# A change to a kernel

A Trainium2 kernel in raw Bass. Each change is traced through the code before it is run; then its result is given, and at the end why.

## The inputs

From the reference program:

~~~python
kernel_name = 'mk_pixart_resid_d1_seqx_r2_b1ee68'
~~~

The reference program's inputs, by name, type and shape:

~~~text
x: float32 [4, 1024, 512]
ctx_1024: float32 [4, 64, 512]
condB_tau: float32 [4]
fside_BxS2_0: float32 [4, 64]
L0_xcond_Wq: float32 [512, 512]
L0_xcond_bq: float32 [512]
L0_xcond_Wk: float32 [512, 512]
L0_xcond_bk: float32 [512]
L0_xcond_Wv: float32 [512, 512]
L0_xcond_bv: float32 [512]
L0_xcond_Wo: float32 [512, 512]
L0_xcond_bo: float32 [512]
L0_ffn_gate_w: float32 [8, 512]
L0_ffn_up_w: float32 [8, 512, 512]
L0_ffn_up_b: float32 [8, 512]
L0_ffn_down_w: float32 [8, 512, 512]
L0_ffn_down_b: float32 [8, 512]
L0_ffn_sh_up_w: float32 [512, 512]
L0_ffn_sh_up_b: float32 [512]
L0_ffn_sh_down_w: float32 [512, 512]
L0_ffn_sh_down_b: float32 [512]
~~~

## The kernel

This version passes the check below. Parts that the changes do not touch are left out, as marked.

~~~python
from contextlib import ExitStack
import numpy as np
import concourse.bass as bass
from concourse import mybir
F32 = mybir.dt.float32
F16 = mybir.dt.float16
BF16 = mybir.dt.bfloat16
I32 = mybir.dt.int32
ALU = mybir.AluOpType
ACT = mybir.ActivationFunctionType
AX = mybir.AxisListType
P = 128
B, S, D, H, SK = 4, 1024, 512, 16, 64
DK = D // H
KB = D // P
TOKENS = B * S
TILES = TOKENS // P
TB = S // P
PAIRS = H // 2
QUADS = H // 4
VW = 2 * DK + 2
E = 8
PLACES = E + 1
TOPK = 2
SB = 2 * P
SLOTS = (TOKENS * TOPK + E * (SB - 1)) // SB
PADS = (SLOTS * SB - TOKENS * TOPK) // P
WSCALE = 16.0
EPS = 1e-5
EARLY = 4
META = 24
ROW = D + META
XROW = 2 * D
HI, LO = 0, 1
PRODUCTS = ((HI, HI), (HI, LO), (LO, HI))
def build_program(nc, x, ctxT, tau, delta, wqT, wkT, wvT, woT, bq, bk, bv, bo,
                  gateT, ffn_w, up_b, down_b, out):
    ctx = ExitStack()
    with ctx:
        def sb(name, shape, dt=F32):
            return ctx.enter_context(nc.sbuf_tensor(name, shape, dt))
        def sem(name):
            return ctx.enter_context(nc.semaphore(name))
        xrows = nc.dram_tensor("xrows", [TILES, P, XROW], F32).ap()
        sorted_rows = nc.dram_tensor("sorted_rows", [SLOTS * SB, ROW], F32).ap()
# ... lines 46 to 52 left out
        def cut(tensor, key, words, dt=F32):
# ... lines 54 to 62 left out
        zero_row = keep(ROW)
        logits = keep(TILES * E).rearrange("p (t e) -> p t e", e=E)
        slot_place = keep(SLOTS, I32)
        pad_pos = keep(PADS, I32)
# ... lines 67 to 81 left out
        rden = keep(H)
        ones3 = keep(P // 2, BF16)[0:3, :]
        cuts["att"] = ATT0
        def att(words, dt=F32):
            return cut(arena, "att", words, dt)
        wq = att(KB * D, F16).rearrange("p (h k n) -> p h k n", h=2, k=KB)
        wo = att(KB * D, F16).rearrange("p (h k n) -> p h k n", h=2, k=KB)
        kblk = att(B * QUADS * 4 * SK).rearrange("p (b g n) -> p b g n", b=B, g=QUADS)
        vblk = att(B * PAIRS * VW, F16).rearrange("p (h b r n) -> p h b r n", h=2, b=B, r=PAIRS)
        delta3 = att(B * SK // 2, BF16)[0:3, :].rearrange("p (b n) -> p b n", b=B)
        bo_b = att(D)
        shb_b = att(D)
        xT = att(2 * KB * S // 2, F16).rearrange("p (h k t) -> p h k t", h=2, k=KB)
        qT = att(2 * KB * 4 * P).rearrange("p (i k t) -> p i k t", i=2, k=KB)
        xin = att(2 * D).rearrange("p (i n) -> p i n", i=2)
        xn1 = att(2 * D).rearrange("p (i n) -> p i n", i=2)
        xhl = att(2 * D, F16).rearrange("p (i h n) -> p i h n", i=2, h=2)
        x_first = arena[:, cuts["att"]:cuts["att"] + TB * D].rearrange("p (t n) -> p t n", t=TB)
        prob = att(2 * H * SK).rearrange("p (i n) -> p i n", i=2)
        phl = att(2 * H * SK, F16).rearrange("p (i h n) -> p i h n", i=2, h=2)
# ... lines 102 to 108 stand in the diff
        xn2 = att(D)
        nT = att(D, F16).rearrange("p (h k t) -> p h k t", h=2, k=KB)
        wstage = att(2 * D).rearrange("p (i n) -> p i n", i=2)
        assert cuts["att"] <= ARENA, cuts["att"]
# ... lines 113 to 123 left out
        v_f = pro(B * D).rearrange("p (b r n) -> p b r n", b=B, r=PAIRS)
# ... lines 125 to 134 left out
        assert cuts["pro"] <= ATT0
# ... lines 136 to 141 left out
        cuts["routed"] = cuts["ffn"]
        def routed(words, dt=F32):
            return cut(arena, "routed", words, dt)
        slot_meta = routed(NMETA * 2 * META).rearrange("p (i u n) -> p i u n", i=NMETA, u=2)
        wbias = routed(2 * D).rearrange("p (u n) -> p u n", u=2)
# ... lines 147 to 153 stand in the diff
        estage = ffn(2 * D).rearrange("p (i n) -> p i n", i=2)
        sc_rows = ffn(NROW * RBUF).rearrange("p (i n) -> p i n", i=NROW)
        eT = ffn(2 * D, F16).rearrange("p (i h k t) -> p i h k t", i=2, h=2, k=KB)
# ... lines 157 to 164 left out
        assert cuts["ffn"] <= ARENA, cuts["ffn"]
        def parts(row):
            return row[:, 0:D].bitcast(F16).rearrange("p (h n) -> p h n", h=2)
        psum = ctx.enter_context(nc.psum_tensor("psum", [P, 8, 512], F32))
        scores_ps = psum[:, 0:2, :].rearrange("p a n -> p (a n)")
# ... lines 170 to 175 stand in the diff
        proj_ps = psum[:, 7, :]
        first_q_ps = (proj_ps, psum[:, 5, :])
        eturn16_ps = [psum[:, 0 + i, :].bitcast(F16).rearrange("p (h k t) -> p h k t", h=2, k=KB) for i in range(2)]
# ... lines 179 to 181 left out
        sdown_ps = [psum[:, 6 + u, :] for u in range(2)]
        def s2(name):
            return [sem(f"{name}0"), sem(f"{name}1")]
        ident_cleared, id_ready, consts_ready = sem("ident_cleared"), sem("id_ready"), sem("consts_ready")
        tau_loaded = sem("tau_loaded")
        v_loaded, wo_split = sem("v_loaded"), sem("wo_split")
        kv_loaded, q_loaded, small_loaded, o_loaded = (
            sem("kv_loaded"), sem("q_loaded"), sem("small_loaded"), sem("o_loaded"))
        ctx2_ready, k_mm, k_read, kblk_ready, v_mm, v_read = (
            sem("ctx2_ready"), sem("k_mm"), sem("k_read"), sem("kblk_ready"), sem("v_mm"), sem("v_read"))
        vblk_ready, pro_dve, w_scaled, w_hi_ready, w_split, tau_ready, delta_ready, cleared = (
            sem("vblk_ready"), sem("pro_dve"), sem("w_scaled"), sem("w_hi_ready"), sem("w_split"),
            sem("tau_ready"), sem("delta_ready"), sem("cleared"))
        first_loaded = s2("first_loaded")
        first_stats, first_mv, first_log, first_guess, first_steps, first_rstd = (
            sem("first_stats"), sem("first_mv"), sem("first_log"), sem("first_guess"), sem("first_steps"),
            sem("first_rstd"))
        trash_zeroed = sem("trash_zeroed")
        xin_loaded = s2("xin_loaded")
        ln1_stats, ln1_mv, ln1_rstd, ln1_done = sem("ln1_stats"), sem("ln1_mv"), sem("ln1_rstd"), sem("ln1_done")
        ln1_guess, ln1_steps, ln2_guess, ln2_steps, ln1_log, ln2_log = (
            sem("ln1_guess"), sem("ln1_steps"), sem("ln2_guess"), sem("ln2_steps"), sem("ln1_log"), sem("ln2_log"))
        xhi_done, xlo_done, xturn_done, xT_ready = sem("xhi_done"), sem("xlo_done"), sem("xturn_done"), sem("xT_ready")
        q_mm, q_ready = sem("q_mm"), sem("q_ready")
        scores_done, max_done, sub_done, exp_done, plo_done = (
            sem("scores_done"), sem("max_done"), sem("sub_done"), sem("exp_done"), sem("plo_done"))
        pturn_done, pT_ready, att_done, rden_done, norm_done = (
            sem("pturn_done"), sem("pT_ready"), sem("att_done"), sem("rden_done"), sem("norm_done"))
        ohi_done, olo_done, oturn_done, oT_ready, proj_done = (
            sem("ohi_done"), sem("olo_done"), sem("oturn_done"), sem("oT_ready"), sem("proj_done"))
        xres_loaded = s2("xres_loaded")
        xres_biased, x1_done, ln2_stats, ln2_mv, ln2_rstd, ln2_done = (
            sem("xres_biased"), sem("x1_done"), sem("ln2_stats"), sem("ln2_mv"), sem("ln2_rstd"), sem("ln2_done"))
        nhi_done, nlo_done, nturn_done, nT_ready, gate_done, logits_ready = (
            sem("nhi_done"), sem("nlo_done"), sem("nturn_done"), sem("nT_ready"), sem("gate_done"), sem("logits_ready"))
        xrow_stored, xrow_ready = s2("xrow_stored"), sem("xrow_ready")
        wstage_loaded = s2("wstage_loaded")
        wst_hi, wst_split = sem("wst_hi"), sem("wst_split")
        passed = sem("passed")
        def settled(eng):
            eng.sem_inc(passed, 1)
        def tiled(b, c):
            return b * TB + c
# ... lines 225 to 236 left out
        def transposes(eng, dst, src_hi_lo, n):
            for h in range(2):
                for k in range(n):
                    last = eng.transpose(dst[:, h, k, :], src_hi_lo[:, h, k * P:(k + 1) * P], ident)
            return last
        def split_products(eng, dst, lhs, rhs):
            n = 0
            for k in range(KB):
                for a, c in PRODUCTS:
                    last = eng.matmul(dst, lhs(a, k), rhs(c, k), start=(n == 0), stop=(n == 3 * KB - 1))
# ... lines 247 to 250 left out
        with nc.Block() as block:
            @block.sync
            def _(sp):
# ... lines 254 to 289 left out
                            sp.wait_ge(xrow_ready, tiled(b, t))
                            sp.dma_start(xrows[bass.ds(tiled(b, t - 1), 1)].rearrange("o p n -> p (o n)"),
                                         xrow[:, (t - 1) % 2, :]).then_inc(xrow_stored[(t - 1) % 2], 16)
# ... lines 293 to 299 stand in the diff
                    act.wait_ge(mv_done, count)
                    y = root[:, i, 0:1]
                    act.activation(y, mv, ACT.Ln, bias=eps_c).then_inc(log_done, 1)
                    act.wait_ge(log_done, count)
                    act.activation(y, y, ACT.Exp, scale=-0.5).then_inc(done, 1)
# ... lines 305 to 313 left out
                act.dma_start(upb, up_b).then_inc(small_loaded, 16)
                act.dma_start(gate_f, gateT.rearrange("(k p) e -> p k e", p=P)).then_inc(small_loaded, 16)
                act.dma_start(bv_b, bcast_rows(bv, P)).then_inc(small_loaded, 16)
# ... lines 317 to 323 stand in the diff
                act.wait_ge(first_log, 1)
                act.activation(root0[:, 0, :], root0[:, 0, :], ACT.Exp, scale=-0.5).then_inc(first_guess, 1)
                def x_hi(m, count):
# ... lines 327 to 330 left out
                    act.activation(xhl[:, m % 2, HI, :], src, ACT.Copy).then_inc(xhi_done, 1)
# ... lines 332 to 343 left out
                def exps(i, count, pt_count=None):
# ... lines 345 to 347 left out
                    act.activation(phl[:, i, HI, :], prob[:, i, :], ACT.Exp)
# ... lines 349 to 356 left out
                for m in range(TB):
                    if m == KB:
                        act.wait_ge(small_loaded, 80)
                        act.activation(gate[:, HI], gate_f, ACT.Copy, scale=WSCALE).then_inc(w_hi_ready, 1)
                        act.wait_ge(q_loaded, 16)
                        act.activation(wq[:, HI], wq_f, ACT.Copy, scale=WSCALE).then_inc(w_hi_ready, 1)
# ... lines 363 to 371 left out
                act.activation(wo[:, HI], wo_f, ACT.Copy, scale=WSCALE)
# ... lines 373 to 376 left out
                def batch(b, first, last):
                    for t in range(TB + 2 * last):
# ... lines 379 to 391 left out
                        if there(first, last, t):
# ... lines 393 to 395 left out
                            w = weights[:, bass.ds(b, 1), t // KB, HI, t % KB, :].rearrange("p o n -> p (o n)")
# ... lines 397 to 419 left out
            def _(pool):
                pool.memset(ident, 0.0).then_inc(ident_cleared, 1)
                pool.wait_ge(ident_cleared, 1)
                pool.affine_select(out=ident, in_=ident, compare_op=ALU.not_equal, fill=1.0, base=0,
                                   pattern=[[-1, P]], channel_multiplier=1).then_inc(id_ready, 1)
                pool.iota(zero_row[:, D:D + 1].bitcast(I32), pattern=[[0, 1]], base=TOKENS,
                          channel_multiplier=1).then_inc(consts_ready, 1)
                def x_lo(m, count):
                    pool.wait_ge(xhi_done, count(1))
                    src = x_first[:, m, :] if m < TB else xn1[:, m % 2, :]
                    pool.tensor_tensor(xhl[:, m % 2, LO, :], src, xhl[:, m % 2, HI, :],
                                       ALU.subtract).then_inc(xlo_done, 1)
                def p_lo(i, count):
                    pool.wait_ge(exp_done, count)
                    pool.tensor_tensor(phl[:, i, LO, :], prob[:, i, :], phl[:, i, HI, :],
                                       ALU.subtract).then_inc(plo_done, 1)
# ... lines 436 to 442 left out
                pool.tensor_tensor(wo[:, LO], wo_f, wo[:, HI], ALU.subtract).then_inc(wo_split, 1)
                def batch(b, first, last):
                    for t in range(TB + last):
                        if there(first, last, t):
                            pool.wait_ge(xres_loaded[t % 2], b * 64 + 16 * (t // 2 + 1))
                            pool.tensor_tensor(xres[:, t % 2, :], xres[:, t % 2, :], bo_b, ALU.add
# ... lines 449 to 451 left out
                        if there(first, last, t - 1):
                            pool.wait_ge(nhi_done, tiled(b, t))
                            hl = xrow[:, (t - 1) % 2, D:].bitcast(F16)
                            pool.tensor_tensor(hl[:, D:], xn2, hl[:, 0:D], ALU.subtract).then_inc(nlo_done, 1)
                            x1 = xrow[:, (t - 1) % 2, 0:D]
                            pool.tensor_tensor(x1, x1, shb_b, ALU.add).then_inc(xrow_ready, 1)
# ... lines 458 to 461 left out
            def _(dve):
                dve.memset(zero_row[:, 0:D], 0.0).then_inc(consts_ready, 1)
                dve.memset(zero_row[:, D + 1:], 0.0).then_inc(consts_ready, 1)
                dve.memset(ones3, 1.0).then_inc(consts_ready, 1)
                dve.memset(eps_c, EPS).then_inc(consts_ready, 1)
# ... lines 467 to 470 left out
                    settled(dve)
                    dve.bn_aggr(mv1[:, m % 2, :], stat1[:, m % 2, :]).then_inc(ln1_mv, 1)
# ... lines 473 to 485 stand in the diff
                    dve.wait_ge(ln1_rstd, count)
                    dve.wait_ge(xlo_done, tile - 1)
                    dve.tensor_scalar(xn1[:, i, :], xin[:, i, :], mv1[:, i, 0:1],
                                      rstd1[:, i:i + 1], ALU.subtract, ALU.mult).then_inc(ln1_done, 1)
                def max_sub(i, count, lo_count=None):
# ... lines 491 to 496 left out
                    dve.tensor_tensor(prob[:, i, :].rearrange("p (h k) -> p h k", h=H), s3,
                                      rowmax[:, i, :].unsqueeze(2).to_broadcast([P, H, SK]),
                                      ALU.subtract).then_inc(sub_done, 1)
# ... lines 500 to 512 left out
                dve.scalar_tensor_tensor(out=term, in0=mv0[:, :, 1], scalar=EPS, in1=guess, op0=ALU.add, op1=ALU.mult
                                         ).then_inc(first_steps, 1)
                dve.wait_ge(first_steps, 1)
                dve.tensor_tensor(term, term, guess, ALU.mult).then_inc(first_steps, 1)
                dve.wait_ge(first_steps, 2)
                dve.tensor_scalar(term, term, -0.5, 1.5, ALU.mult, ALU.add).then_inc(first_steps, 1)
                dve.wait_ge(first_steps, 3)
                dve.tensor_tensor(root, term, guess, ALU.mult).then_inc(first_rstd, 1)
                dve.wait_ge(first_rstd, 1)
                for m in range(FIRST):
                    dst = x_first[:, m, :] if m < TB else xn1[:, 0, :]
                    dve.tensor_scalar(dst, first_tile(m), mv0[:, m, 0:1], root[:, m:m + 1], ALU.subtract, ALU.mult
# ... lines 525 to 531 left out
                step(dve.memset(vblk[:, :, :, :, 2 * DK:], 0.0))
                step(dve.memset(vblk[0:SK, HI, :, :, 2 * DK], WSCALE))
                step(dve.memset(vblk[SK:P, HI, :, :, 2 * DK + 1], WSCALE))
                dve.wait_ge(tau_loaded, 64)
                dve.tensor_scalar(tau_k, tau_b, float(DK) ** -0.5, None, ALU.mult).then_inc(tau_ready, 1)
                dve.wait_ge(id_ready, 1)
                step(dve.tensor_scalar(delta_f[0:3], delta_f[0:3], float(DK) ** -0.5, None, ALU.mult))
                for i in range(3):
                    step(dve.tensor_copy(delta_p[0:3], delta_f[0:3]))
                    step(dve.tensor_tensor(delta_f[0:3], delta_f[0:3], delta_p[0:3], ALU.subtract))
                    if i == 0:
                        step(dve.tensor_scalar(delta_s[0:3], delta_p[0:3], ident[0:3, 0:1], None, ALU.mult))
                    else:
                        step(dve.scalar_tensor_tensor(out=delta_s[0:3], in0=delta_p[0:3],
                                                      scalar=ident[0:3, i:i + 1], in1=delta_s[0:3],
                                                      op0=ALU.mult, op1=ALU.add))
# ... lines 548 to 551 left out
                def w_lo(dst, src, hi, n):
                    dve.wait_ge(w_hi_ready, n)
                    dve.scalar_tensor_tensor(out=dst, in0=src, scalar=WSCALE, in1=hi, op0=ALU.mult, op1=ALU.subtract
# ... lines 555 to 557 left out
                for g in range(QUADS):
                    dve.wait_ge(k_read, g + 1)
                    for j in range(4):
                        r = slice(j * DK, (j + 1) * DK)
                        ins = dve.tensor_tensor(kblk[r, :, g, j * SK:(j + 1) * SK], k_f[r, g],
                                                tau_k[r, :].unsqueeze(2).to_broadcast([DK, B, SK]), ALU.mult)
                    ins.then_inc(kblk_ready, 1)
                for b in range(B):
                    if b == 0:
                        dve.wait_ge(small_loaded, 80)
                    if b == 2:
                        w_lo(gate[:, LO], gate_f, gate[:, HI], 1)
                        w_lo(wq[:, LO], wq_f, wq[:, HI], 2)
                    dve.wait_ge(v_mm, b + 1)
                    for j in range(2):
                        r, c = slice(j * SK, (j + 1) * SK), slice(j * DK, (j + 1) * DK)
                        ins = dve.tensor_tensor(
                            v_f[r, b, :, c], psum[r, 2 + b % 2, :].rearrange("p (r n) -> p r n", r=PAIRS)[:, :, c],
                            bv_b[r].rearrange("p (r n) -> p r n", r=PAIRS)[:, :, c], ALU.add)
# ... lines 577 to 579 left out
                    hi, lo = vblk[:, HI, b, :, 0:2 * DK], vblk[:, LO, b, :, 0:2 * DK]
                    step(dve.tensor_scalar(hi, v_f[:, b], WSCALE, None, ALU.mult))
                    ins = dve.scalar_tensor_tensor(out=lo, in0=v_f[:, b], scalar=WSCALE, in1=hi,
                                                   op0=ALU.mult, op1=ALU.subtract)
# ... lines 584 to 586 left out
                def batch(b, first, last):
                    for t in range(TB + last):
                        if there(first, last, t + 1):
                            max_sub((t + 1) % 2, tiled(b, t + 2), tiled(b, t))
                        if there(first, last, t - 1):
# ... lines 592 to 596 left out
                            dve.scalar_tensor_tensor(out=x1, in0=proj_ps, scalar=1.0 / WSCALE, in1=xres[:, i, :],
                                                     op0=ALU.mult, op1=ALU.add).then_inc(x1_done, 1)
# ... lines 599 to 602 left out
                            dve.bn_aggr(mv2, stat2).then_inc(ln2_mv, 1)
                        if there(first, last, t):
                            dve.wait_ge(att_done, tiled(b, t + 1))
# ... lines 606 to 620 stand in the diff
                            if not (first and t == 1):
                                dve.wait_ge(nlo_done, tiled(b, t - 1))
                            dve.tensor_scalar(xn2, x1, mv2[:, 0:1], rstd2, ALU.subtract, ALU.mult).then_inc(ln2_done, 1)
# ... lines 624 to 626 left out
                        if there(first, last, t):
# ... lines 628 to 630 left out
                            dve.scalar_tensor_tensor(out=w[LO], in0=wstage[:, t % 2, :], scalar=WSCALE, in1=w[HI],
                                                     op0=ALU.mult, op1=ALU.subtract).then_inc(wst_split, 1)
# ... lines 633 to 636 left out
            def _(pe):
                def scores(b, col, qi):
                    for a in range(2):
# ... lines 640 to 645 left out
                        last = pe.matmul(bank, ones3, delta3[:, bass.ds(b, 1), :].to_broadcast([3, PAIRS, SK]),
# ... lines 647 to 651 left out
                def project_q(q, dst=proj_ps):
                    half = (q // KB) % 2
                    split_products(pe, dst,
# ... lines 655 to 705 left out
                def batch(b, first, last):
                    for t in range(TB + 2 * last):
                        if there(first, last, t):
                            pe.wait_ge(plo_done, tiled(b, t + 1))
                            pe.wait_ge(pT_ready, tiled(b, t))
                            transposes(pe, probT_ps, phl[:, t % 2], PAIRS).then_inc(pturn_done, 1)
# ... lines 712 to 716 left out
                        if there(first, last, t - 1):
                            if first and t == 1:
                                pe.wait_ge(wo_split, 1)
                            pe.wait_ge(oT_ready, tiled(b, t))
                            pe.wait_ge(q_ready, tiled(b, min(t + KB + 1, TB) if last else t + KB + 1))
                            split_products(pe, proj_ps, lambda part, k: oT[:, part, k, :],
# ... lines 723 to 729 stand in the diff
                                for n, (h, i) in enumerate(PRODUCTS):
                                    mm = pe.matmul(att_ps[:, r, 0:VW], pT[:, h, r, :],
                                                   vblk[:, i, bass.ds(b, 1), r, :].rearrange("p o n -> p (o n)"),
# ... lines 733 to 748 left out
                        if there(first, last, t):
                            pe.wait_ge(olo_done, tiled(b, t + 1))
# ... lines 751 to 754 left out
                            transposes(pe, turn16_ps, ohl, KB).then_inc(oturn_done, 1)
# ... lines 756 to 760 left out
                            next_scores(b, first, last, t + 2)
                batches(pe, batch)
# ... lines 763 to 769 stand in the diff
        iota_i = rt(1, N_IOTA).rearrange("p a c -> p (a c)").bitcast(I32)
        iota_f = rt(1, N_IOTA).rearrange("p a c -> p (a c)")
        slot_f, thresholds, ranks_f, pad_f = (iota_f[:, 0:SLOTS], iota_f[:, SLOTS:SLOTS + TILES],
                                              iota_f[:, SLOTS + TILES:N_IOTA - PADS], iota_f[:, N_IOTA - PADS:])
        before = rt(1, P, F16).rearrange("p a c -> p (a c)")
# ... lines 775 to 789 left out
        base, pad_start = rt(E, 1), rt(E, 1)
        pad_ge, pad_sum = rt(PADS, E), rt(PADS, 1)
        slot_ge = rt(SLOTS, E)
        slot_sum = rt(SLOTS, 1)
        assert cuts["rt"] <= FFN0
        prefix_ps = psum[:, 6, 0:TILES * E].rearrange("p (t e) -> p t e", e=E)
        totals_ps = psum[:, 7, 0:TILES * E].rearrange("p (t e) -> p t e", e=E)
        def stage_sems(tag):
            names = ("turned", "eT_ready", "up_done", "silu_done", "hhi_done", "hidden_split", "down_done", "y_done")
            return [sem(f"{tag}_{n}") for n in names]
        def up_product(pe, dst, place, j):
            for m in range(KB):
                n = 0
                for k in range(KB):
                    for a, c in PRODUCTS:
                        w = weights[:, place, 0, a, k, m * P:(m + 1) * P] if isinstance(place, int) else \
                            weights[:, bass.ds(place, 1), 0, a, k, m * P:(m + 1) * P].rearrange("p o n -> p (o n)")
                        last = pe.matmul(dst[:, m * P:(m + 1) * P], w, eT[:, j, c, k, :],
# ... lines 808 to 810 left out
        def down_product(pe, dst, place, j):
            n = 0
            for k in range(KB):
                for a, c in PRODUCTS:
                    w = weights[:, place, 1, c, k, :] if isinstance(place, int) else \
                        weights[:, bass.ds(place, 1), 1, c, k, :].rearrange("p o n -> p (o n)")
                    last = pe.matmul(dst, hhl[:, j, a, k * P:(k + 1) * P], w, start=(n == 0), stop=(n == 3 * KB - 1))
# ... lines 818 to 824 left out
        def split_hidden(dve, j, silu_done, hhi_done, hidden_split, count):
            dve.wait_ge(silu_done, count)
            dve.tensor_copy(hhl[:, j, HI, :], hid).then_inc(hhi_done, 1)
            dve.wait_ge(hhi_done, count)
            dve.tensor_tensor(hhl[:, j, LO, :], hid, hhl[:, j, HI, :], ALU.subtract).then_inc(hidden_split, 1)
        TI = 6
        row_loaded = [sem(f"row_loaded{i}") for i in range(NROW)]
        x1_loaded = [sem(f"x1_loaded{i}") for i in range(NROW)]
        sc_loaded = [sem(f"sc_loaded{i}") for i in range(NROW)]
        scattered = [sem(f"scattered{i}") for i in range(NROW)]
        turned, eT_ready, up_done, silu_done, hhi_done, hidden_split, down_done, y_done = stage_sems("shared")
        meta_copied = sem("meta_copied")
        y_stored = s2("y_stored")
        estage_loaded = s2("estage_loaded")
        est_hi, est_split = sem("est_hi"), sem("est_split")
        POOL_CHUNKS = 6
        est_scaled, est_split_first = sem("est_scaled"), sem("est_split_first")
        CHUNKS = [[0, 1], [2], [3], [4, 5], [6], [7], [], []]
        NBODY2 = PLACES - EARLY
        with nc.Block() as block:
# ... lines 845 to 890 left out
            def _(act):
# ... lines 892 to 906 left out
                def body(b, first, last):
                    for t in range(TI + 2 * last):
# ... lines 909 to 912 left out
                        for j in CHUNKS[t]:
                            act.wait_ge(estage_loaded[j % 2], b * 64 + 16 * (j // 2 + 1))
                            w = weights[:, bass.ds(b + EARLY, 1), j // KB, HI, j % KB, :].rearrange("p o n -> p (o n)")
# ... lines 916 to 923 left out
            def _(pool):
                pool.iota(iota_i[:, 0:SLOTS], pattern=[[1, SLOTS]], base=0, channel_multiplier=0)
                pool.iota(iota_i[:, SLOTS:SLOTS + TILES], pattern=[[SB, TILES]], base=0, channel_multiplier=0)
                pool.iota(iota_i[:, SLOTS + TILES:N_IOTA - PADS], pattern=[[-1, E]], base=E, channel_multiplier=0)
                pool.iota(iota_i[:, N_IOTA - PADS:], pattern=[[P, PADS]], base=0, channel_multiplier=1
                          ).then_inc(iotas_ready, 1)
                pool.iota(meta[:, :, 0].bitcast(I32), pattern=[[P, TILES]], base=0, channel_multiplier=1
# ... lines 931 to 938 left out
                pool.affine_select(out=before, in_=before, compare_op=ALU.is_gt, fill=0.0, base=0,
                                   pattern=[[1, P]], channel_multiplier=-1).then_inc(consts2, 1)
# ... lines 941 to 944 left out
                for j in range(POOL_CHUNKS):
                    pool.wait_ge(est_scaled, j + 1)
                    pool.tensor_tensor(weights[:, EARLY, j // KB, LO, j % KB, :], estage[:, j % 2, :],
                                       weights[:, EARLY, j // KB, HI, j % KB, :], ALU.subtract
                                       ).then_inc(est_split_first, 1)
                pool.wait_ge(routed, 1)
                def body(b, first, last):
                    tiles = TI + 2 * last
                    for t in range(tiles):
# ... lines 954 to 961 left out
                        pool.tensor_copy(sc_rows[:, i, D:D + META + TOPK].bitcast(I32),
                                         meta[:, bass.ds(b * TI + t, 1), :].rearrange("p o n -> p (o n)").bitcast(I32)
# ... lines 964 to 966 left out
                        for k in range(TOPK):
                            pool.indirect_dma_start(
                                out=sorted_rows[:, :],
                                out_offset=bass.IndirectOffsetOnAxis(
                                    ap=sc_rows[:, i, D + META + k:D + META + k + 1].bitcast(U32), axis=0),
# ... lines 972 to 978 stand in the diff
                                                                         axis=0),
                                    in_=zero_row, in_offset=None).then_inc(pads_scattered, 16)
                bodies(pool, NBODY2, body)
                pool.wait_ge(pads_scattered, 16 * PADS)
# ... lines 983 to 985 left out
            def _(dve):
# ... lines 987 to 992 left out
                def over_experts(v):
                    return v.unsqueeze(2).to_broadcast([P, TILES, E])
                ranks = ranks_f.unsqueeze(1).to_broadcast([P, TILES, E])
                def pick(scores, weight, one_hot):
                    step(dve.tensor_reduce(weight, scores, AX.X, ALU.max))
                    step(dve.tensor_tensor(scratch8, scores, over_experts(weight), ALU.is_equal))
                    step(dve.tensor_tensor(scratch8, scratch8, ranks, ALU.mult))
                    step(dve.tensor_reduce(found, scratch8, AX.X, ALU.max))
                    step(dve.tensor_tensor(one_hot, ranks, over_experts(found), ALU.is_equal))
                def pick_first():
                    step(dve.tensor_reduce(top, logits, AX.X, ALU.max))
                    dve.tensor_tensor(shifted, logits, over_experts(top), ALU.subtract).then_inc(softmax_sub, 1)
# ... lines 1005 to 1008 left out
                    step(dve.tensor_reduce(best, shifted, AX.X, ALU.add))
                    step(dve.reciprocal(best, best))
                    step(dve.tensor_tensor(prob8, shifted, over_experts(best), ALU.mult))
                    pick(prob8, w_first, first_hot)
                def pick_second():
                    step(dve.scalar_tensor_tensor(out=masked, in0=first_hot, scalar=-2.0, in1=prob8,
                                                  op0=ALU.mult, op1=ALU.add))
                    pick(masked, w_second, second_hot)
                    dve.tensor_tensor(picks16, first_hot, second_hot, ALU.add).then_inc(picked, 1)
                def weigh():
                    step(dve.tensor_tensor(best, w_first, w_second, ALU.add))
                    step(dve.tensor_scalar(best, best, 1e-20, None, ALU.add))
                    step(dve.reciprocal(best, best))
                    step(dve.tensor_tensor(w_first, w_first, best, ALU.mult))
                    step(dve.tensor_tensor(w_second, w_second, best, ALU.mult))
                    step(dve.tensor_tensor(scratch8, first_hot, over_experts(w_first), ALU.mult))
                    step(dve.tensor_tensor(masked, second_hot, over_experts(w_second), ALU.mult))
                    step(dve.tensor_tensor(meta[:, :, 1:E + 1], scratch8, masked, ALU.add))
                    step(dve.tensor_scalar(meta[:, :, E + 1:2 * E + 1], meta[:, :, 1:E + 1], 1.0 / WSCALE, None,
                                           ALU.mult))
                def sum_tiles():
# ... lines 1030 to 1033 left out
                    for n, shift in enumerate((1, 2, 4, 8, 16)):
                        dst = sums[n % 2]
                        step(dve.tensor_tensor(dst[:, PAD_T:, :], src[:, PAD_T:, :],
                                               src[:, PAD_T - shift:PAD_T + TILES - shift, :], ALU.add))
                        src = dst
                    return src[:, PAD_T:, :]
                def start_experts(up_to):
                    step(dve.tensor_tensor(counts, up_to[:, TILES - 1, :].unsqueeze(2).to_broadcast([P, E, TILES]),
                                           thresholds.unsqueeze(1).to_broadcast([P, E, TILES]), ALU.is_gt))
                    step(dve.tensor_reduce(used, counts, AX.X, ALU.add))
                    step(dve.tensor_copy(count, up_to[:, TILES - 1, :]))
                    src = used_count_pad
                    for n, shift in enumerate((1, 2, 4)):
                        dst = ends[n % 2]
                        step(dve.tensor_tensor(dst[:, :, PAD_E:], src[:, :, PAD_E:],
                                               src[:, :, PAD_E - shift:PAD_E + E - shift], ALU.add))
                        src = dst
                    end = src[:, :, PAD_E:]
                    step(dve.tensor_tensor(starts, end, used_count, ALU.subtract))
                    step(dve.tensor_scalar(base, starts[:, 0, :], float(SB), None, ALU.mult))
                    return end[:, 0, :]
                def place_pairs(up_to):
                    step(dve.tensor_tensor(places_f, up_to, totals, ALU.subtract))
                    step(dve.tensor_tensor(places_f, prefix_ps, places_f, ALU.add))
                    step(dve.tensor_tensor(places_f, places_f, base.unsqueeze(1).to_broadcast([P, TILES, E]), ALU.add))
                    for k, one_hot in enumerate((first_hot, second_hot)):
                        step(dve.tensor_tensor(scratch8, places_f, one_hot, ALU.mult))
                        step(dve.tensor_reduce(pos_f, scratch8, AX.X, ALU.add))
                        ins = dve.tensor_copy(meta[:, :, META + k].bitcast(I32), pos_f)
                        if k == 0:
                            step(ins)
                    ins.then_inc(routed, 1)
                def place_slots(end):
                    step(dve.tensor_tensor(slot_ge, slot_f.unsqueeze(2).to_broadcast([P, SLOTS, E]),
                                           end.unsqueeze(1).to_broadcast([P, SLOTS, E]), ALU.is_ge))
                    step(dve.tensor_reduce(slot_sum, slot_ge, AX.X, ALU.add))
                    step(dve.tensor_scalar(slot_place, slot_sum, 1.0, float(E), ALU.add, ALU.min))
                def place_pads():
                    step(dve.tensor_tensor(pad_start, base, starts[:, 1, :], ALU.subtract))
                    step(dve.tensor_tensor(pad_ge, pad_f.unsqueeze(2).to_broadcast([P, PADS, E]),
# ... lines 1074 to 1076 left out
                    dve.tensor_tensor(pad_pos, pad_sum, pad_f, ALU.add).then_inc(pads_placed, 1)
                pick_first()
                split_hidden(dve, 0, silu_done, hhi_done, hidden_split, 1)
                def body(b, first, last):
                    for t in range(TI + 2 * last):
# ... lines 1082 to 1091 left out
                        for j in CHUNKS[t]:
# ... lines 1093 to 1097 left out
                            dve.scalar_tensor_tensor(out=w[LO], in0=estage[:, j % 2, :], scalar=WSCALE, in1=w[HI],
                                                     op0=ALU.mult, op1=ALU.subtract).then_inc(est_split, 1)
# ... lines 1100 to 1142 left out
        meta_landed = [sem(f"meta_landed{i}") for i in range(NMETA)]
        sup_done, ssilu_done, shi_done, shid_split = (
            sem("sup_done"), sem("ssilu_done"), sem("shi_done"), sem("shid_split"))
        sdown_done, sy_done, bias_weighted, added = (
            sem("sdown_done"), sem("sy_done"), sem("bias_weighted"), sem("added"))
        sorted_16 = sorted_rows.bitcast(F16)
        with nc.Block() as block:
# ... lines 1150 to 1152 left out
            def _(sp):
                for n in range(SLOTS):
# ... lines 1155 to 1158 left out
                    if n >= NMETA:
                        sp.wait_ge(added, 16 * (2 * (n - NMETA) + 2))
# ... lines 1161 to 1187 left out
                        silu(n + 1, place)
            @block.gpsimd
            def _(pool):
# ... lines 1191 to 1203 stand in the diff
                def split(n):
                    for a in range(2):
                        dve.wait_ge(ssilu_done, 2 * n + a + 1)
# ... lines 1207 to 1209 left out
                        hi, lo = (shl[:, n % 2, h, 2 * a:2 * a + 2, :] for h in (HI, LO))
                        dve.tensor_copy(hi, hid_a).then_inc(shi_done, 1)
                        dve.wait_ge(shi_done, 2 * n + a + 1)
                        dve.tensor_tensor(lo, hid_a, hi, ALU.subtract).then_inc(shid_split, 1)
                split(0)
                for n in range(SLOTS):
                    if n + 1 < SLOTS:
                        split(n + 1)
                    place = place_of(dve, n)
# ... lines 1219 to 1227 stand in the diff
            def _(pe):
                def up(n, place):
                    pe.wait_ge(sT_landed[n % 2], 16 * (n // 2 + 1))
# ... lines 1231 to 1241 left out
                def down(n, place):
                    pe.wait_ge(shid_split, 2 * n + 2)
                    for u in range(2):
                        if n >= 1:
                            pe.wait_ge(sy_done, 2 * (n - 1) + u + 1)
                        split_products(pe, sdown_ps[u], lambda part, k: shl[:, n % 2, part, k, u * P:(u + 1) * P],
# ... lines 1248 to 1281 left out
def kernel(**inputs):
    import concourse.bacc as bacc
    from concourse.bass_utils import run_bass_kernel_spmd
# ... lines 1285 to 1291 stand in the diff
~~~

## The check

Each version is built for the chip and then run in the instruction-level simulator with its race detector on. The run must end, and the outputs must be finite and agree with the reference within bounds. A version can fail by a data race, a semaphore race, a deadlock, NaN or inf, wrong values, a read of memory that it has not written, or a refusal by the build. The simulator fills memory that was never written with NaN and refuses most reads of bytes that still belong to an earlier tile. The race detector takes semaphore waits and drains, with what follows from them, as order. Queue order serves between TensorE's matmuls and transposes, except in the row-tile case below; on another engine it does not order a compute instruction's write after an earlier compute instruction's read, whatever the distance. It also counts as data races, when nothing orders them, two engines on one PSUM bank and 32-partition quadrant, reads included; two matmuls from different row tiles of one tiling mode into one bank and quadrant; and two Pool instructions in which different Q7 cores both read or both write the same 16 partitions, the cores being counted from each operand's start partition. A wait on an engine's compute instruction covers its earlier compute instructions. Most reads of SBUF or PSUM bytes last written under another tensor's name are refused, padding included.

## Change 1, to the kernel above

~~~diff
--- before.py
+++ after.py
@@ -102,7 +102,6 @@
         assert TB * D <= 4 * H * SK
         pT = att(H * SK, F16).rearrange("p (h r t) -> p h r t", h=2, r=PAIRS)
         xres = att(2 * D).rearrange("p (i n) -> p i n", i=2)
-        att_o = att(D)
         ohl = att(D, F16).rearrange("p (h n) -> p h n", h=2)
         oT = att(D, F16).rearrange("p (h k t) -> p h k t", h=2, k=KB)
         xrow = att(2 * XROW).rearrange("p (i n) -> p i n", i=2)
@@ -147,7 +146,7 @@
         sT = routed(2 * KB * SB, F16).rearrange("p (i h k t) -> p i h k t", i=2, h=2, k=KB)
         shid = routed(KB * SB).rearrange("p (m t) -> p m t", m=KB)
         shl = routed(2 * KB * SB, F16).rearrange("p (i h k t) -> p i h k t", i=2, h=2, k=KB)
-        sout = routed(2 * D).rearrange("p (i n) -> p i n", i=2)
+        sout = routed(4 * D).rearrange("p (i u n) -> p i u n", i=2, u=2)
         assert cuts["routed"] <= ARENA, cuts["routed"]
         x1_rows = ffn(NROW * D).rearrange("p (i n) -> p i n", i=NROW)
         rows = ffn(NROW * D).rearrange("p (i n) -> p i n", i=NROW)
@@ -170,6 +169,7 @@
         probT_ps = psum[:, 2:4, :].rearrange("p a n -> p (a n)").bitcast(F16).rearrange(
             "p (h r t) -> p h r t", h=2, r=PAIRS)
         att_ps = psum[:, 4:6, :].rearrange("p a n -> p (a n)").rearrange("p (r n) -> p r n", r=PAIRS)
+        att_o = att_ps[:, :, 0:2 * DK].rearrange("p r (j n) -> p r j n", j=2)
         gate_ps = psum[:, 4, VW:VW + E]
         turn_ps = psum[:, 6, :]
         turn16_ps = turn_ps.bitcast(F16).rearrange("p (h k t) -> p h k t", h=2, k=KB)
@@ -293,7 +293,7 @@
                 batches(sp, batch)
                 sp.wait_ge(xrow_stored[0], 16 * TILES // 2)
                 sp.wait_ge(xrow_stored[1], 16 * TILES // 2)
-                sp.wait_ge(trash_zeroed, 16)
+                sp.wait_ge(trash_zeroed, 32)
             @block.scalar
             def _(act):
                 def guess(i, count, mv, root, mv_done, log_done, done):
@@ -317,7 +317,9 @@
                 act.dma_start(bo_b, bcast_rows(bo, P)).then_inc(small_loaded, 16)
                 act.dma_start(shb_b, bcast_rows(down_b[0], P)).then_inc(small_loaded, 16)
                 act.wait_ge(consts_ready, 5)
-                act.dma_start(out[TOKENS:TOKENS + P, :], zero_row[:, 0:D]).then_inc(trash_zeroed, 16)
+                for u in range(2):
+                    act.dma_start(out[TOKENS + u * P:TOKENS + (u + 1) * P, :], zero_row[:, 0:D]
+                                  ).then_inc(trash_zeroed, 16)
                 act.wait_ge(first_mv, FIRST)
                 act.wait_ge(consts_ready, 5)
                 act.activation(root0[:, 0, :], mv0[:, :, 1], ACT.Ln, bias=eps_c).then_inc(first_log, 1)
@@ -473,13 +475,11 @@
                 def newton(dst, count, var, root, i, guess_done, steps_done, done):
                     y, u = root[:, i, 0:1], root[:, i, 1:2]
                     dve.wait_ge(guess_done, count)
-                    dve.scalar_tensor_tensor(out=u, in0=var, scalar=EPS, in1=y, op0=ALU.add, op1=ALU.mult
-                                             ).then_inc(steps_done, 1)
+                    dve.tensor_scalar(u, var, EPS, y, ALU.add, ALU.mult).then_inc(steps_done, 1)
                     dve.wait_ge(steps_done, count * 2 - 1)
                     dve.tensor_scalar(u, u, y, -0.5, ALU.mult, ALU.mult).then_inc(steps_done, 1)
                     dve.wait_ge(steps_done, count * 2)
-                    dve.scalar_tensor_tensor(out=dst, in0=u, scalar=1.5, in1=y, op0=ALU.add, op1=ALU.mult
-                                             ).then_inc(done, 1)
+                    dve.tensor_scalar(dst, u, 1.5, y, ALU.add, ALU.mult).then_inc(done, 1)
                 def norm1(m, count, tile):
                     i = m % 2
                     newton(rstd1[:, i:i + 1], count, mv1[:, i, 1:2], root1, i, ln1_guess, ln1_steps, ln1_rstd)
@@ -606,15 +606,15 @@
                             dve.reciprocal(rden.rearrange("p (r j) -> p r j", r=PAIRS),
                                            att_ps[:, :, 2 * DK:VW]).then_inc(rden_done, 1)
                             dve.wait_ge(rden_done, tiled(b, t + 1))
-                            dve.tensor_tensor(att_o.rearrange("p (r j n) -> p r j n", r=PAIRS, j=2),
-                                              att_ps[:, :, 0:2 * DK].rearrange("p r (j n) -> p r j n", j=2),
-                                              rden.rearrange("p (r j) -> p r j", r=PAIRS).unsqueeze(3)
+                            dve.tensor_tensor(att_o, att_o, rden.rearrange("p (r j) -> p r j", r=PAIRS).unsqueeze(3)
                                               .to_broadcast([P, PAIRS, 2, DK]), ALU.mult).then_inc(norm_done, 1)
                             dve.wait_ge(norm_done, tiled(b, t + 1))
                             dve.wait_ge(oturn_done, tiled(b, t))
-                            dve.tensor_copy(ohl[:, HI, :], att_o).then_inc(ohi_done, 1)
+                            o_hi, o_lo = (ohl[:, h, :].rearrange("p (r j n) -> p r j n", r=PAIRS, j=2)
+                                          for h in (HI, LO))
+                            dve.tensor_copy(o_hi, att_o).then_inc(ohi_done, 1)
                             dve.wait_ge(ohi_done, tiled(b, t + 1))
-                            dve.tensor_tensor(ohl[:, LO, :], att_o, ohl[:, HI, :], ALU.subtract).then_inc(olo_done, 1)
+                            dve.tensor_tensor(o_lo, att_o, o_hi, ALU.subtract).then_inc(olo_done, 1)
                         if there(first, last, t - 1):
                             newton(rstd2, tiled(b, t), mv2[:, 1:2], root2, 0, ln2_guess, ln2_steps, ln2_rstd)
                             dve.wait_ge(ln2_rstd, tiled(b, t))
@@ -723,7 +723,7 @@
                                            lambda part, k: wo[:, part, k, :]).then_inc(proj_done, 1)
                         if there(first, last, t):
                             pe.wait_ge(pT_ready, tiled(b, t + 1))
-                            pe.wait_ge(norm_done, tiled(b, t))
+                            pe.wait_ge(olo_done, tiled(b, t))
                             if there(first, last, t - 3):
                                 pe.wait_ge(logits_ready, tiled(b, t - 2))
                             for r in range(PAIRS):
@@ -763,7 +763,9 @@
         consts2, iotas_ready, picked, prefix_done, softmax_sub, softmax_exp, routed = (
             sem("consts2"), sem("iotas_ready"), sem("picked"), sem("prefix_done"), sem("softmax_sub"),
             sem("softmax_exp"), sem("routed"))
-        pads_placed, pads_scattered = sem("pads_placed"), sem("pads_scattered")
+        pads_placed, pads_scattered, second_trash = sem("pads_placed"), sem("pads_scattered"), sem("second_trash")
+        PAD_ORDER = [*range(0, PADS, 2), *range(1, PADS, 2)]
+        assert PADS % 2 == 0
         route_step, downb_loaded = sem("route_step"), sem("downb_loaded")
         U32 = mybir.dt.uint32
         N_IOTA = SLOTS + TILES + E + PADS
@@ -972,7 +974,13 @@
                                 in_=sc_rows[:, i, 0:ROW], in_offset=None).then_inc(scattered[i], 16)
                         if last:
                             pool.wait_ge(pads_placed, 1)
-                            for pad in range(2 * t, min(2 * t + 2, PADS)):
+                            for i in range(2 * t, min(2 * t + 2, PADS)):
+                                if i == PADS // 2:
+                                    pool.wait_ge(pads_scattered, 16 * (PADS // 2))
+                                    pool.iota(zero_row[:, D:D + 1].bitcast(I32), pattern=[[0, 1]], base=TOKENS + P,
+                                              channel_multiplier=1).then_inc(second_trash, 1)
+                                    pool.wait_ge(second_trash, 1)
+                                pad = PAD_ORDER[i]
                                 pool.indirect_dma_start(
                                     out=sorted_rows[:, :],
                                     out_offset=bass.IndirectOffsetOnAxis(ap=pad_pos[:, pad:pad + 1].bitcast(U32),
@@ -1191,13 +1199,13 @@
                 for n in range(SLOTS):
                     for u in range(2):
                         pool.wait_ge(sy_done, 2 * n + u + 1)
-                        if 2 * n + u > 0:
-                            pool.wait_ge(added, 16 * (2 * n + u))
+                        if u == 0 and n >= 1:
+                            pool.wait_ge(added, 32 * n)
                         pool.indirect_dma_start(
                             out=out[:, :],
                             out_offset=bass.IndirectOffsetOnAxis(ap=slot_meta[:, n % NMETA, u, 0:1].bitcast(U32),
                                                                  axis=0),
-                            in_=sout[:, u, :], in_offset=None, compute_op=ALU.add).then_inc(added, 16)
+                            in_=sout[:, n % 2, u, :], in_offset=None, compute_op=ALU.add).then_inc(added, 16)
                 pool.wait_ge(added, 16 * 2 * SLOTS)
             @block.vector
             def _(dve):
@@ -1219,9 +1227,9 @@
                     for u in range(2):
                         dve.wait_ge(sdown_done, 2 * n + u + 1)
                         dve.wait_ge(bias_weighted, 2 * n + u + 1)
-                        if n >= 1:
-                            dve.wait_ge(added, 16 * (2 * (n - 1) + u + 1))
-                        dve.scalar_tensor_tensor(out=sout[:, u, :], in0=sdown_ps[u],
+                        if n >= 2:
+                            dve.wait_ge(added, 32 * (n - 1))
+                        dve.scalar_tensor_tensor(out=sout[:, n % 2, u, :], in0=sdown_ps[u],
                                                  scalar=slot_meta[:, n % NMETA, u, bass.ds(E + place, 1)],
                                                  in1=wbias[:, u, :], op0=ALU.mult, op1=ALU.add).then_inc(sy_done, 1)
             @block.tensor
@@ -1285,7 +1293,7 @@
     nc = bacc.Bacc("TRN2", target_bir_lowering=False, num_devices=1)
     arrays = {f"in_{k}": v for k, v in layout(inputs).items()}
     args = [nc.dram_tensor(f"in_{k}", arrays[f"in_{k}"].shape, F32, kind="ExternalInput").ap() for k in INPUTS]
-    out = nc.dram_tensor("out", (TOKENS + P, D), F32, kind="ExternalOutput").ap()
+    out = nc.dram_tensor("out", (TOKENS + 2 * P, D), F32, kind="ExternalOutput").ap()
     build_program(nc, *args, out)
     r = run_bass_kernel_spmd(nc, [arrays], core_ids=[0])
     return r.results[0]["out"][:TOKENS].reshape(B, S, D)
~~~

### Trace

1. Hunks in order.
   - `att_o` leaves the arena (512 words). `sout` grows to `routed(4 * D)`, viewed [i, u, n]. `att_o` becomes a view of `att_ps`, banks 4 and 5.
   - `trash_zeroed` is waited at 32, with two DMAs zeroing rows TOKENS to TOKENS+255.
   - `newton` uses `tensor_scalar` twice in place of `scalar_tensor_tensor`.
   - The normalise step writes PSUM in place; `o_hi` and `o_lo` read it.
   - PE waits `olo_done` instead of `norm_done` before the att matmuls.
   - `second_trash`, `PAD_ORDER` and a second `iota` on `zero_row[:, D]` appear.
   - Scatter-adds run in pairs per slot, with `added` waited at 32n. `out` gains P rows.

2. Space. The att region shrinks by 512 words, and later names only shift down. `x_first` starts after `xhl`, before the removed name, so its alias onto `prob` and `phl` stays: TB*D = 4096 = 4*16*64. `sout` goes from 1024 to 2048 words, 4 KiB more. The printed routed part is wbias 1024, sT 2048, shid 1024, shl 2048, sout 2048, plus metadata. FFN0 and ARENA are left out, so the total cannot be formed.

3. `newton`: `tensor_scalar(u, var, EPS, y, ALU.add, ALU.mult)` gives (var+EPS)*y, the old value. The last step gives (u+1.5)*y. An immediate with a [P,1] pointer already occurs in `tensor_scalar(u, u, y, -0.5, ...)`. All are fp32, and `y` is covered by `dve.wait_ge(guess_done, count)`. Each step still waits for the one before.

4. Operand legality of the PSUM `att_o`. The multiply has one PSUM tensor input, with `rden` in SBUF. `o_lo` takes `att_o` from PSUM and `o_hi` from SBUF. The Trainium skill's PSUM page allows VectorE only one PSUM tensor input and requires 4-byte writes; both hold, since the output is fp32. The `p r j n` shape is [128, 8, 2, 32], as in the old multiply. `o_hi` views 512 fp16 as 8*2*32, the head order that the old flat `att_o` had.

5. In-place order. The reciprocal reads columns 64:66 of each r, and the multiply rewrites columns 0:64 after `rden_done`. `o_hi` follows `dve.wait_ge(norm_done, tiled(b, t + 1))`, and `o_lo` follows `ohi_done`. Every same-engine read after write has its wait.

6. Can the next att matmuls overwrite `att_o` early? At b=0, t=0 PE waits `olo_done` 0. At t=1 it waits 1, which is `o_lo` of tile 0; at t=7 it waits 7. `o_lo` follows `o_hi` on DVE, so both reads are done. Is there a cycle? PE already passed `pe.wait_ge(olo_done, tiled(b, t + 1))` in iteration t-1, before the transposes, so the new wait asks nothing later. `o_hi` of tile t waits for `oturn_done` tiled(b, t), issued in iteration t-1. No cycle forms.

7. Bank 4 also holds `gate_ps` (columns 66:74). DVE now reads banks 4 and 5 until `olo_done`, where it used to stop at `norm_done`. Can a gate matmul or the logits read fall in that longer window? `if there(first, last, t - 3): pe.wait_ge(logits_ready, tiled(b, t - 2))` shows that logits of tile t-3 are finished before att of tile t. So the gate of tile t-2 fits after att of tile t, in iteration t. If it stands after `pe.wait_ge(olo_done, tiled(b, t + 1))`, it is ordered behind the DVE reads, and the logits read follows `gate_done`. If it stands in lines 733 to 748 behind some `norm_done` wait, it would collide. The gate's own lines are left out. Tile t+1's att waits for those logits, so DVE's next access is behind them. The printed lines show no collision.

8. Bank 5 also serves `first_q_ps`. That name belongs to the first q projections, whose lines are left out; the batch use of `project_q` defaults to bank 7. Nothing printed puts bank 5 use inside the new window.

9. Trash rows. `consts_ready` 5 is four DVE memsets plus the Pool iota. Two DMAs give 32, and SP waits for 32, so the total is complete. Destinations are TOKENS to +127 and +128 to +255, inside the larger `out`; `kernel` still returns `[:TOKENS]`.

10. Pads. SLOTS = (8192 + 8*255)//256 = 39; PADS = (9984 - 8192)/128 = 14, which is even. TI*5 = 30 tiles, and the last body has 8 trips. With t=0..2, i covers 0..5; t=3 covers 6 and 7; t=6 covers 12 and 13; t=7 gives an empty range. PAD_ORDER yields 0,2,...,12 for i=0..6, then 1,3,...,13. At i=7 exactly seven pad DMAs are out, and the wait is 112, so all of them have read `zero_row`. Then the iota writes base 4224 and `second_trash` is waited before the next DMA. The earlier trash-zeroing DMA reads only columns 0:D. `i` also names the row slot in the outer loop; the inner loop stands last in a trip, and the assignment of the outer `i` is left out.

11. May the two adds of one slot hit the same `out` row? A slot of 256 positions belongs to one expert, and a token picks an expert once, so real rows differ. Pad number q = 128*pad + p gets row TOKENS + (q mod 256): even pads take the first 128 rows, odd pads the second. The pads of one slot are consecutive q, at most 256 of them, so their rows differ. Empty tail slots carry 256 consecutive q. The skill's DMA page warns that overlapping accumulates lose additions; here nothing overlaps within a slot.

12. Between slots: for n=1, Pool waits for `added` 32 before u=0; for n=38, 1216. All adds of the earlier slot have landed, so a token's two experts and repeated trash rows stay ordered. Would a detector take the indirect target as the whole tensor? The passing code sends k=0 and k=1 to `sorted_rows[:, :]` without a wait between them, so disjoint rows are accepted there.

13. `added` counts and `sout` reuse. DVE at n=2 waits for 32 before writing `sout[:, 0]`, so slot 0's adds are done. At n=38 it waits for 1184, covering slot 36. Can slot n-1's increments fill the count early? Pool issues those only after `added` reaches 32*(n-1). SP's wait is 16*(2*(n-NMETA)+2) = 32*(n-NMETA+1), also a slot boundary; an odd multiple of 16 would be ambiguous, and none is printed. The final wait is 1248. DVE at n=1 writes the fresh half without a wait. `sy_done` u=0 and u=1 still gate each add.

14. Weighing. The pairing of the adds is closed by q mod 256 together with `pool.wait_ge(added, 32 * n)`. The riskiest new access is DVE's longer read of bank 4; `pe.wait_ge(olo_done, tiled(b, t))` closes it against att, and the gate's place is the only unseen point. If that were wrong, a bank race would come first. The forecast is a pass.

Verdict before the run: it passes the check (chance of passing: 80 in 100).

### Result

The version passed the check. It also gave the right result on a Trainium2 chip.

## Why change 1 passed

A near version failed with a data race:

~~~text
RaceCondition: Single-core race (core 0)
READ(out) without proper synchronization with prior op WRITE(out) that updates added to 176, but this READ only waited on added >= 160. Both are SDMA packets (numbered per (queue, engine) ring, over the whole run, in the order their producers registered them): prior is packet #120 on SWDGE queue 0 (qPoolDynamic) engine 0; current is packet #121 on SWDGE queue 0 (qPoolDynamic) engine 0: same ring (engine 0), but no packet from #120 up to (not including) #121 carries DMB, and a bit on the later packet itself orders nothing before it. Remedy: DMB on the earlier packet (or one between them) if the [cut]
[cut]
~~~

From that version to this one (the hunks that bear on the fault; 6 others are left out):

~~~diff
--- before.py
+++ after.py
@@ -294,5 +294,5 @@
                 sp.wait_ge(xrow_stored[0], 16 * TILES // 2)
                 sp.wait_ge(xrow_stored[1], 16 * TILES // 2)
-                sp.wait_ge(trash_zeroed, 16)
+                sp.wait_ge(trash_zeroed, 32)
             @block.scalar
             def _(act):
@@ -318,5 +318,7 @@
                 act.dma_start(shb_b, bcast_rows(down_b[0], P)).then_inc(small_loaded, 16)
                 act.wait_ge(consts_ready, 5)
-                act.dma_start(out[TOKENS:TOKENS + P, :], zero_row[:, 0:D]).then_inc(trash_zeroed, 16)
+                for u in range(2):
+                    act.dma_start(out[TOKENS + u * P:TOKENS + (u + 1) * P, :], zero_row[:, 0:D]
+                                  ).then_inc(trash_zeroed, 16)
                 act.wait_ge(first_mv, FIRST)
                 act.wait_ge(consts_ready, 5)
@@ -973,5 +975,11 @@
                         if last:
                             pool.wait_ge(pads_placed, 1)
-                            for pad in range(2 * t, min(2 * t + 2, PADS)):
+                            for i in range(2 * t, min(2 * t + 2, PADS)):
+                                if i == PADS // 2:
+                                    pool.wait_ge(pads_scattered, 16 * (PADS // 2))
+                                    pool.iota(zero_row[:, D:D + 1].bitcast(I32), pattern=[[0, 1]], base=TOKENS + P,
+                                              channel_multiplier=1).then_inc(second_trash, 1)
+                                    pool.wait_ge(second_trash, 1)
+                                pad = PAD_ORDER[i]
                                 pool.indirect_dma_start(
                                     out=sorted_rows[:, :],
@@ -1286,5 +1294,5 @@
     arrays = {f"in_{k}": v for k, v in layout(inputs).items()}
     args = [nc.dram_tensor(f"in_{k}", arrays[f"in_{k}"].shape, F32, kind="ExternalInput").ap() for k in INPUTS]
-    out = nc.dram_tensor("out", (TOKENS + P, D), F32, kind="ExternalOutput").ap()
+    out = nc.dram_tensor("out", (TOKENS + 2 * P, D), F32, kind="ExternalOutput").ap()
     build_program(nc, *args, out)
     r = run_bass_kernel_spmd(nc, [arrays], core_ids=[0])
~~~

The change issues the two scatter-adds of a slot with no wait on `added` between them (the `sy_done` wait before each orders DVE's write of `sout`, not the other add): in its loop Pool waits on `added` only `if u == 0 and n >= 1: pool.wait_ge(added, 32 * n)`. An accumulating DMA reads its destination and writes it later with nothing holding the bytes (the Trainium skill's DMA page), so the two adds must name different `out` rows.

Real rows differ if a slot belongs to one expert and a token picks that expert once. Padding rows all came from one `zero_row`, whose index was TOKENS plus the partition, only 128 distinct rows. A slot with more than 128 pads therefore named a trash row twice. The near version lacks the second trash block, and its message shows this: a READ of `out` that waited for `added >= 160` against a WRITE that brings it to 176. 160 is 32*5, so likely u=1 of slot 5 against u=0 of the same slot.

Here `PAD_ORDER` sends even pads with base TOKENS and odd pads with `base=TOKENS + P`. Pad q gets row TOKENS + q mod 256, and a slot holds at most 256 consecutive q. `pool.wait_ge(pads_scattered, 16 * (PADS // 2))` guards the rewrite of the index, and the enlarged `out` holds the rows. That q runs consecutively within a slot rests partly on left-out lines of `place_pads`.

The trace in hindsight. The forecast was right. Step 11 decided it, with step 10's count of seven pad DMAs and a wait of 112; step 12 closes the order between slots. Recounted: 39 slots, 14 pads, 32 at n=1, 1216 at n=38, 1184 for DVE at n=38, 1248 at the end.



Steps 7 and 8 rested on left-out gate and first-projection lines, step 2 on the unseen ARENA and FFN0, and step 11 on the unseen pad position arithmetic. The pass settles these for the simulator, and the chip run gave the right result. Step 12's doubt about the detector is settled too: disjoint rows of `out` are accepted, while the near version's message shows shared ones are refused.

To carry over. When a wait between two accumulating indirect DMAs is removed, check that every index in the pair is distinct, padding and trash rows included: a trash block must have as many rows as the adds left unordered together can name.
